# A change to a kernel

A Trainium2 kernel in raw Bass. Each change is traced through the code before it is run; then its result is given, and at the end why.

## The inputs

From the reference program:

~~~python
kernel_name = 'mk_seq_postln_d1_jaxref_r4_233e1b'
_drawn_inputs = setup_inputs
def setup_inputs(seed: int=0):
    np.random.seed(seed)
    _w = jnp.asarray
    def _L0_attn_setup():
        import jax, jax.numpy as jnp
        import numpy as np
        D_MODEL = 512
        HEADS = 16
        HEAD_DIM = D_MODEL // HEADS
        key = jax.random.key(seed)
        k1, k2, k3 = jax.random.split(key, 3)
        B, S = (1, 512)
        x = jax.random.normal(k1, (B, S, D_MODEL), dtype=jnp.float32)
        Wqkv_w = jax.random.normal(k2, (D_MODEL + 2 * HEAD_DIM, D_MODEL), dtype=jnp.float32) * D_MODEL ** (-0.5)
        Wqkv_b = jnp.zeros((D_MODEL + 2 * HEAD_DIM,), dtype=jnp.float32)
        out_w = jax.random.normal(k3, (D_MODEL, D_MODEL), dtype=jnp.float32) * D_MODEL ** (-0.5)
        out_b = jnp.zeros((D_MODEL,), dtype=jnp.float32)
        return {'x': x, 'Wqkv_w': Wqkv_w, 'Wqkv_b': Wqkv_b, 'out_w': out_w, 'out_b': out_b}
    _L0_attn_in = _L0_attn_setup()
    def _L0_ffn_setup():
        import jax, jax.numpy as jnp
        import numpy as np
        B, S, D, E, FF, TOPK = (4, 512, 512, 8, 128, 2)
        key = jax.random.key(seed)
        k0, k1, k2, k3, k4 = jax.random.split(key, 5)
        x = jax.random.normal(k0, (B, S, D), dtype=jnp.float32)
        router_w = jax.random.normal(k1, (E, D), dtype=jnp.float32) * 0.02
        w1 = jax.random.normal(k2, (E, D, FF), dtype=jnp.float32) * 0.02
        w2 = jax.random.normal(k3, (E, FF, D), dtype=jnp.float32) * 0.02
        w3 = jax.random.normal(k4, (E, D, FF), dtype=jnp.float32) * 0.02
        return {'x': x, 'router_w': router_w, 'w1': w1, 'w2': w2, 'w3': w3}
    _L0_ffn_in = _L0_ffn_setup()
    _d = {'L0_attn_x': _L0_attn_in['x'], 'L0_attn_Wqkv_w': _L0_attn_in['Wqkv_w'], 'L0_attn_Wqkv_b': _L0_attn_in['Wqkv_b'], 'L0_attn_out_w': _L0_attn_in['out_w'], 'L0_attn_out_b': _L0_attn_in['out_b'], 'L0_ffn_router_w': _L0_ffn_in['router_w'], 'L0_ffn_w1': _L0_ffn_in['w1'], 'L0_ffn_w2': _L0_ffn_in['w2'], 'L0_ffn_w3': _L0_ffn_in['w3']}
    _x0 = _d['L0_attn_x']
    _d['L0_attn_x'] = jax.random.normal(jax.random.fold_in(jax.random.key(seed), 1), (2, 2048, 512), dtype=_x0.dtype)
    del _x0
    return _d
def setup_inputs(seed=0):
    import zlib
    import numpy as np
    out = dict(_drawn_inputs(seed))
    spreads = {'L0_attn_Wqkv_b': (0.0, 0.1), 'L0_attn_out_b': (0.0, 0.1)}
    factors = {'L0_ffn_router_w': 3.723, 'L0_ffn_w1': 3.29, 'L0_ffn_w2': 3.215, 'L0_ffn_w3': 3.214}
    for name, (base, spread) in spreads.items():
        noise = np.random.default_rng([zlib.crc32(name.encode()), seed]).standard_normal(out[name].shape)
        drawn = base * np.exp(spread * noise) if base else spread * noise
        out[name] = jnp.asarray(drawn.astype(out[name].dtype))
    for name, factor in factors.items():
        out[name] = (out[name] * factor).astype(out[name].dtype)
    return out
~~~

## The kernel

This version passes the check below. Parts that the changes do not touch are left out, as marked.

~~~python
from contextlib import ExitStack, nullcontext
import concourse.bass as bass
from concourse import mybir
F32, F32R, BF16, U32 = mybir.dt.float32, mybir.dt.float32r, mybir.dt.bfloat16, mybir.dt.uint32
ACT, ALU, AX = mybir.ActivationFunctionType, mybir.AluOpType, mybir.AxisListType.X
P = 128
B, S, D = 2, 2048, 512
H, HD = 16, 32
E, FF = 8, 128
EPS = 1e-5
SCALE = HD ** -0.5
BT = 512
NG = S // BT
DC = D // P
TB = BT // P
NQ = S // P
HC = P // HD
HJ = H // HC
W = H * P
HW = W // 2
PAIR = 2 * P
NP = 5
LAG = 2
CLAG = 2
DLAG = 4
DLAG0 = 3
BOUND = 60.0
BOUND_KV = 1e9
EARLY, LATE = range(5), range(5, E)
VCOLS = 1344
TILES = [(q, k) for q in range(NQ) for k in [q] + list(range(q))]
FIRST = [TILES.index((q, q)) for q in range(NQ)]
LAST = [FIRST[q] + q for q in range(NQ)]
NT = len(TILES)
ADDS = NT - NQ
PV_ORDER = [t for q in range(NQ) for t in
            ([FIRST[q] + 1, FIRST[q]] + list(range(FIRST[q] + 2, LAST[q] + 1)) if q % TB
             else range(FIRST[q], LAST[q] + 1))]
def denominators_at(t):
    return [q for q in range(NQ) if LAST[q] + (DLAG0 if q < TB else DLAG) == t]
def adds_until(t):
    return t - TILES[t][0] if t != FIRST[TILES[t][0]] else t - TILES[t][0] + 1
CHUNKS = [[(c, min(BT, (q + 1) * P - c)) for c in range(0, (q + 1) * P, BT)] for q in range(NQ)]
BLOCK_MAXIMA = [sum(H * len(CHUNKS[q]) for q in range(TB * g, TB * (g + 1))) for g in range(NG)]
def build(nc, xT, x, wqkvT, bq, bvk, owT, ob, rT, w1, w2, w3, out):
    ctx = ExitStack()
    with ctx:
        def sb(name, shape, dt=F32):
            return ctx.enter_context(nc.sbuf_tensor(name, shape, dt))
        def sem(name):
            return ctx.enter_context(nc.semaphore(name))
        wq_hi = sb("wq_hi", [P, DC, D + 2 * HD], F32R)
        wq_lo = sb("wq_lo", [P, DC, D + 2 * HD], F32R)
        ow_hi = sb("ow_hi", [P, DC, D], F32R)
        ow_lo = sb("ow_lo", [P, DC, D], F32R)
        rT_sb = sb("rT_sb", [P, DC, HD])
        fold_sel = sb("fold_sel", [P, E])
        w1_sb = sb("w1_sb", [P, E, DC, FF], BF16)
        w3_sb = sb("w3_sb", [P, E, DC, FF], BF16)
        w2_sb = sb("w2_sb", [P, E, D], BF16)
        bq_sb = sb("bq_sb", [P, DC])
        bvk_sb = sb("bvk_sb", [2 * HD, 1])
        ob_sb = sb("ob_sb", [P, D])
        ident = sb("ident", [P, P])
        ones = sb("ones", [P, HD])
        iota8 = sb("iota8", [P, E])
        mhalf = sb("mhalf", [P, TB])
        pick = sb("pick", [P, E], F32R)
        q_hi = sb("q_hi", [P, HJ, BT], F32R)
        q_lo = sb("q_lo", [P, HJ, BT], F32R)
        k_st = sb("k_st", [P, S], F32R)
        v_sb = sb("v_sb", [P, NQ, HD])
        q_st = [sb(f"q_st{i}", [P, H, PAIR], F32R) for i in range(2)]
        prob = [sb(f"prob{i}", [P, W]) for i in range(NP)]
        psum_k = [sb(f"psum_k{i}", [P, W]) for i in range(2)]
        rden = sb("rden", [P, BT])
        ctxn = sb("ctxn", [P, HJ, BT])
        head_pick = sb("head_pick", [P, HC], BF16)
        ones_b = sb("ones_b", [HD, 1], BF16)
        norms = sb("norms", [P, 2])
        top_norms = sb("top_norms", [P, 2])
        kv_top = sb("kv_top", [P, 1])
        verdict = sb("verdict", [P, 3])
        no_shift = sb("no_shift", [P, 1], mybir.dt.int32)
        causal_min = sb("causal_min", [P, P])
        chunk_max = sb("chunk_max", [P, NG])
        row_max = sb("row_max", [P, TB, H])
        minus_max = sb("minus_max", [P, TB, H])
        res = [sb(f"res{i}", [P, TB, D]) for i in range(2)]
        stats = sb("stats", [P, TB, 6])
        mv = sb("mv", [P, TB, 2])
        rstd = sb("rstd", [P, TB])
        rsc = sb("rsc", [P, TB, E])
        top8 = sb("top8", [P, TB, E])
        tidx = sb("tidx", [P, TB, E], U32)
        tix = sb("tix", [P, TB, 2])
        dtop = sb("dtop", [P, TB])
        etop = sb("etop", [P, TB])
        den2 = sb("den2", [P, TB])
        wtop = sb("wtop", [P, TB, 2])
        g01 = sb("g01", [P, TB, 2, E])
        gate = sb("gate", [P, TB, E])
        ghl = sb("ghl", [P, TB, 2 * E])
        gT = sb("gT", [P, BT], F32R)
        pick_f = prob[1][:, 0:E]
        x1T = prob[0][:, :].rearrange("p (c t) -> p c t", c=DC)
        hT = psum_k[0][:, :].bitcast(BF16).rearrange("p (e t) -> p e t", e=E)
        silu = [prob[1][:, i * BT:(i + 1) * BT] for i in range(4)]
        prod = [prob[2][:, i * BT:(i + 1) * BT] for i in range(4)]
        rpart = rden
        x1Tb = prob[3][:, 0:DC * BT // 2].bitcast(BF16).rearrange("p (c t) -> p c t", c=DC)
        squares = psum_k[1][:, 0:HJ * BT // 2].bitcast(BF16).rearrange("p (j t) -> p j t", j=HJ)
        squares_kv = psum_k[1][0:HD, HJ * BT // 2:(HJ + 2) * BT // 2].bitcast(BF16).rearrange("p (n t) -> p n t", n=2)
        vT_sb = psum_k[1][0:HD, (HJ + 2) * BT // 2:(HJ + 4) * BT // 2]
        xT_raw = [res[i][:, :, :].rearrange("p t d -> p (t d)").rearrange("p (c t) -> p c t", c=DC) for i in range(2)]
        stack_rows = q_st[0][:, :, :].rearrange("p h n -> p (h n)").rearrange("p (n c t) -> p n c t", n=2, c=DC)
        xT_hi, xT_lo = stack_rows[:, 0], stack_rows[:, 1]
        wq_raw = [prob[2 + c // 2][:, (c % 2) * (D + 2 * HD):(c % 2 + 1) * (D + 2 * HD)] for c in range(DC)]
        ow_raw = psum_k[0][:, :].rearrange("p (c e) -> p c e", c=DC)
        ctx_hi, ctx_lo = q_hi, q_lo
        sc = ctx.enter_context(nc.psum_tensor("sc", [P, 3, 2, 512], F32))
        LOW = [sc[:, i // 2, i % 2, :] for i in range(6)]
        top = [ctx.enter_context(nc.psum_tensor(f"bank{i}", [P, 512], F32)) for i in (6, 7)]
        first_in = [sem(f"first_in{c}") for c in range(DC)]
        biases_in = sem("biases_in")
        first_high = sem("first_high")
        first_low = sem("first_low")
        ow_high = sem("ow_high")
        ow_low = sem("ow_low")
        weights_in = sem("weights_in")
        experts_in = sem("experts_in")
        const_step = sem("const_step")
        consts_ready = sem("consts_ready")
        pick_ready = sem("pick_ready")
        rT_cleared = sem("rT_cleared")
        xT_in = sem("xT_in")
        res_in = [sem(f"res_in{i}") for i in range(2)]
# ... lines 138 to 191 left out
        max_scored = sem("max_scored")
        max_read = sem("max_read")
        max_step = sem("max_step")
        max_ready = sem("max_ready")
        waited_apart = sem("waited_apart")
        GAIN = {
# ... lines 198 to 214 left out
        def count(b, s, n):
            assert n > 0, (s, n)
            return b * GAIN[s] + n
        def if_more(eng, b, g):
            return eng.If(b < B - 1) if g + 1 == NG else nullcontext()
        def gate_bank(e):
            return top[(e + 1) % 2]
        def q_bank(g, j):
            return LOW[j - 2] if g == 0 and j >= 2 else top[j % 2][:, :]
        def free_slot(g):
            return (2 * FIRST[TB * (g + 1) % NQ] + 2) % 3
        def early_down(g):
            return free_slot(g) == 5 % 3
        def down_bank(g, t):
            return LOW[2 * free_slot(g) + t] if t < 2 else top[t - 2][:, :]
        block = ctx.enter_context(nc.Block())
        @block.sync
        def _(sp):
            for c in range(DC):
                sp.dma_start(xT_raw[0][:, c, :], xT[0, c * P:(c + 1) * P, 0:BT]).then_inc(first_in[c], 16)
            def load_x(seq, g):
                sp.dma_start(res[g % 2][:, :, :], x[seq, (g % NG) * BT:(g % NG + 1) * BT, :]
                             .rearrange("(t p) d -> p t d", p=P)).then_inc(res_in[g % 2], 16)
            def stack_queries(b, g):
                sp.wait_ge(low_out, count(b, low_out, 5 * (g + 1)))
                for half in range(2):
                    for c in range(HC):
                        for part in range(4):
                            src = (q_hi, q_hi, q_lo, q_lo)[part]
                            sp.dma_start(
                                q_st[half][part * HD:(part + 1) * HD, c * HJ:(c + 1) * HJ, :].bitcast(F32),
                                src[c * HD:(c + 1) * HD, :, half * PAIR:(half + 1) * PAIR].bitcast(F32),
                            ).then_inc(stack_in[half][c], 16)
            sp.wait_ge(first_low, 2 * DC)
            load_x(0, 0)
            stack_queries(0, 0)
            with sp.Fori(0, B) as b:
                def sequence_of(g):
                    return b if g < NG else nc.s_assert_within(
                        b + 1, 1, B - 1, skip_runtime_bounds_check_because="if_more is around it")
                def load_xT(g):
                    sp.dma_start(xT_raw[g % 2], xT[sequence_of(g), :, (g % NG) * BT:(g % NG + 1) * BT]
                                 .rearrange("(c p) t -> p c t", p=P)).then_inc(xT_in, 16)
                def store(g):
                    for t in range(TB):
                        sp.wait_ge(out_ready, count(b, out_ready, TB * g + t + 1))
                        sp.sem_inc(waited_apart, 1)
                        row = g * BT + t * P
                        sp.dma_start(out[b, row:row + P, :], res[g % 2][:, t, :]).then_inc(stored[g % 2], 16)
                for g in range(NG):
                    if g:
                        store(g - 1)
                    with if_more(sp, b, g):
                        if g:
                            sp.wait_ge(stored[(g + 1) % 2], count(b, stored[(g + 1) % 2], 16 * TB * ((g + 1) // 2)))
                            sp.sem_inc(waited_apart, 1)
                        load_xT(g + 1)
                        sp.wait_ge(xT_low, count(b, xT_low, g + 1))
                        sp.sem_inc(waited_apart, 1)
                        load_x(sequence_of(g + 1), g + 1)
                        stack_queries(b, g + 1)
                store(NG - 1)
                sp.wait_ge(stored[(NG - 1) % 2], count(b, stored[(NG - 1) % 2], GAIN[stored[(NG - 1) % 2]]))
                sp.sem_inc(waited_apart, 1)
            sp.wait_ge(stored[0], B * GAIN[stored[0]])
            sp.wait_ge(stored[1], B * GAIN[stored[1]])
        @block.gpsimd
        def _(pool):
            steps = [0]
            def step(ins):
                steps[0] += 1
                ins.then_inc(const_step, 1)
                pool.wait_ge(const_step, steps[0])
            nc.gpsimd.memset(rT_sb[:, :, :], 0.0).then_inc(rT_cleared, 1)
            step(nc.gpsimd.memset(ident[:, :], 0.0))
            step(nc.gpsimd.affine_select(out=ident[:, :], in_=ident[:, :], compare_op=ALU.not_equal, fill=1.0,
                                         base=0, pattern=[[-1, P]], channel_multiplier=1))
            step(nc.gpsimd.memset(pick_f, 0.0))
            for off in (0, E):
                step(nc.gpsimd.affine_select(out=pick_f, in_=pick_f, compare_op=ALU.not_equal,
                                             fill=1.0, base=-off, pattern=[[-1, E]],
                                             channel_multiplier=1))
            for e in range(E):
                step(nc.gpsimd.memset(iota8[:, e:e + 1], float(e)))
            step(nc.gpsimd.memset(ones[:, :], 1.0))
            step(nc.gpsimd.memset(ones_b[:, :], 1.0))
            step(nc.gpsimd.memset(kv_top[:, :], 0.0))
            step(nc.gpsimd.memset(head_pick[:, :], 1.0))
            step(nc.gpsimd.affine_select(out=head_pick[:, :], in_=head_pick[:, :], compare_op=ALU.is_ge, fill=0.0,
                                         base=0, pattern=[[-HD, HC]], channel_multiplier=1))
            step(nc.gpsimd.affine_select(out=head_pick[:, :], in_=head_pick[:, :], compare_op=ALU.is_ge, fill=0.0,
                                         base=HD - 1, pattern=[[HD, HC]], channel_multiplier=-1))
            step(nc.gpsimd.memset(causal_min[:, :], 3e38))
            step(nc.gpsimd.affine_select(out=causal_min[:, :], in_=causal_min[:, :], compare_op=ALU.is_ge,
                                         fill=-3e38, base=0, pattern=[[-1, P]], channel_multiplier=1))
            step(nc.gpsimd.memset(mhalf[:, :], -0.5))
            step(nc.gpsimd.memset(ghl[:, :, :], 0.0))
            step(nc.gpsimd.memset(fold_sel[:, :], 0.0))
            for c in range(HC):
                step(nc.gpsimd.affine_select(out=fold_sel[:, :], in_=fold_sel[:, :], compare_op=ALU.not_equal,
                                             fill=1.0, base=-c * HD, pattern=[[-1, E]], channel_multiplier=1))
            nc.gpsimd.memset(rden[:, :], 0.0).then_inc(consts_ready, 1)
            pool.wait_ge(first_in[DC - 1], 2 * 16)
            for dst, src in ((w1_sb, w1), (w3_sb, w3)):
                for c in range(DC):
                    pool.dma_start(dst[:, :, c, :], src[:, c * P:(c + 1) * P, :].rearrange("e p f -> p e f")).then_inc(experts_in, 16)
            pool.dma_start(w2_sb[:, :, :], w2.rearrange("e f d -> f e d")).then_inc(experts_in, 16)
            def top_of_norms(b, g):
                pool.wait_ge(norms_ready, count(b, norms_ready, g + 1))
                pool.sem_inc(waited_apart, 1)
                nc.gpsimd.partition_all_reduce(top_norms[:, :], norms[:, :], P,
                                               bass.bass_isa.ReduceOp.max).then_inc(top_ready, 1)
            top_of_norms(0, 0)
            pool.wait_ge(weights_in, 3 * 16)
            with pool.Fori(0, B) as b:
                def mask(q):
                    t = FIRST[q]
                    for half in range(2):
                        pool.wait_ge(exped, count(b, exped, 2 * t + half + 1))
                        pool.sem_inc(waited_apart, 1)
                        tile = prob[t % NP][:, half * HW:(half + 1) * HW].rearrange("p (h q) -> p h q", h=H // 2)
                        nc.gpsimd.affine_select(out=tile, in_=tile, compare_op=ALU.is_ge, fill=0.0, base=0,
                                                pattern=[[0, H // 2], [1, P]], channel_multiplier=-1).then_inc(masked, 1)
                def add(t):
                    q, _ = TILES[t]
                    acc, cols = psum_k[q % 2], slice(VCOLS, W)
                    pool.wait_ge(exped, count(b, exped, 2 * (t + 1)))
                    first = prob[(t - 1) % NP] if t - 1 == FIRST[q] else acc
                    if t - 1 == FIRST[q]:
                        pool.wait_ge(masked, count(b, masked, 2 * (q + 1)))
                        if q >= 3:
                            pool.wait_ge(summed, count(b, summed, q - 1))
                    else:
                        pool.wait_ge(add_g, count(b, add_g, adds_until(t) - 1))
                    nc.gpsimd.tensor_tensor(out=acc[:, cols], in0=first[:, cols],
                                            in1=prob[t % NP][:, cols], op=ALU.add).then_inc(add_g, 1)
                def add_bias(g, t):
                    pool.wait_ge(res_in[g % 2], count(b, res_in[g % 2], 16 * (g // 2 + 1)))
                    nc.gpsimd.tensor_tensor(out=res[g % 2][:, t, :], in0=res[g % 2][:, t, :],
                                            in1=ob_sb[:, :], op=ALU.add).then_inc(biased, 1)
                def make_rstd(n):
                    pool.wait_ge(mv_ready, count(b, mv_ready, n))
                    pool.sem_inc(waited_apart, 1)
                    nc.gpsimd.tensor_scalar(rstd[:, :], mv[:, :, 1], EPS, None, ALU.add).then_inc(eps_in, 1)
                    pool.wait_ge(eps_in, count(b, eps_in, n))
                    nc.gpsimd.tensor_tensor(out=rstd[:, :], in0=rstd[:, :], in1=mhalf[:, :],
                                            op=ALU.pow).then_inc(rstd_ready, 1)
                for g in range(NG):
                    for q in range(TB * g, TB * (g + 1)):
                        mask(q)
                        if q == TB * g and g:
                            make_rstd(2 * g)
                        if q % TB and q > 1:
                            add(LAST[q - 1])
                        for t in range(FIRST[q] + 1, LAST[q] + (q % TB == TB - 1)):
                            add(t)
                        for t in ([0], [1], [2, 3], [])[q % TB]:
                            add_bias(g, t)
                    with if_more(pool, b, g):
                        pool.wait_ge(xT_high, count(b, xT_high, g + 1))
                        nc.gpsimd.tensor_tensor(out=xT_lo, in0=xT_raw[(g + 1) % 2],
                                                in1=xT_hi.bitcast(F32), op=ALU.subtract).then_inc(xT_low, 1)
                    make_rstd(2 * g + 1)
                    with if_more(pool, b, g):
                        top_of_norms(b, g + 1)
                make_rstd(2 * NG)
        @block.scalar
        def _(act):
            for c in range(DC):
                act.dma_start(wq_raw[c], wqkvT[c * P:(c + 1) * P, :]).then_inc(first_in[c], 16)
            act.dma_start(bq_sb[:, :], bq).then_inc(biases_in, 16)
            act.dma_start(bvk_sb[:, :], bvk).then_inc(biases_in, 16)
            act.wait_ge(rT_cleared, 1)
            nc.scalar.activation(etop[:, :], rT_sb[:, 0, E:E + TB], ACT.Copy)
            for c in range(DC):
                act.wait_ge(first_in[c], 2 * 16)
                nc.scalar.activation(wq_hi[:, c, :], wq_raw[c], ACT.Copy).then_inc(first_high, 1)
                nc.scalar.activation(xT_hi[:, c, :], xT_raw[0][:, c, :], ACT.Copy).then_inc(first_high, 1)
            act.dma_start(rT_sb[:, :, 0:E], rT.rearrange("(c p) e -> p c e", p=P)).then_inc(weights_in, 16)
            act.dma_start(ob_sb[:, :], ob.rearrange("(a n) -> a n", a=1).broadcast_to([P, D])).then_inc(weights_in, 16)
            act.dma_start(ow_raw, owT.rearrange("(c p) e -> p c e", p=P)).then_inc(weights_in, 16)
            act.wait_ge(biases_in, 2 * 16)
            def split_high_k(b, g):
                act.wait_ge(projected, count(b, projected, 5 * g + 1))
                cols = slice((g % NG) * BT, (g % NG + 1) * BT)
                nc.scalar.activation(vT_sb[:, :], LOW[4][0:HD, :], ACT.Identity, bias=bvk_sb[0:HD, :])
                for part in (0, 2):
                    last = nc.scalar.activation(k_st[part * HD:(part + 1) * HD, cols], LOW[4][HD:2 * HD, :],
                                                ACT.Identity, bias=bvk_sb[HD:2 * HD, :])
                last.then_inc(high_out, 1)
            def square_kv(b, g):
                cols = slice((g % NG) * BT, (g % NG + 1) * BT)
                if g:
                    act.wait_ge(normed, count(b, normed, g))
                act.wait_ge(high_out, count(b, high_out, 5 * g + 1))
                nc.scalar.activation(squares_kv[:, 0, :], vT_sb[:, :], ACT.Square)
                nc.scalar.activation(squares_kv[:, 1, :], k_st[0:HD, cols].bitcast(F32), ACT.Square)
            def split_high_q(b, g, j):
                act.wait_ge(projected, count(b, projected, 5 * g + 2 + j))
                nc.scalar.activation(q_hi[:, j, :], q_bank(g, j), ACT.Identity,
                                     bias=bq_sb[:, j:j + 1]).then_inc(high_out, 1)
            def square_q(b, g, j):
                act.wait_ge(high_out, count(b, high_out, 5 * g + 2 + j))
                ins = nc.scalar.activation(squares[:, j, :], q_hi[:, j, :].bitcast(F32), ACT.Square)
                if j == HJ - 1:
                    ins.then_inc(squared, 1)
            split_high_k(0, 0)
            for j in range(HJ):
                split_high_q(0, 0, j)
            square_kv(0, 0)
            for j in range(HJ):
                square_q(0, 0, j)
            act.wait_ge(weights_in, 3 * 16)
            nc.scalar.activation(ow_hi[:, :, :], ow_raw, ACT.Copy).then_inc(ow_high, 1)
            act.wait_ge(consts_ready, 1)
            act.wait_ge(const_step, 6)
            nc.scalar.activation(pick[:, :], pick_f, ACT.Copy).then_inc(pick_ready, 1)
            nc.scalar.activation(gT[:, :], rden[:, :], ACT.Copy).then_inc(pick_ready, 1)
            act.wait_ge(pick_ready, 2)
            with act.Fori(0, B) as b:
                def exp_tile(t):
                    q, _ = TILES[t]
                    if t >= NP:
                        act.wait_ge(pv_done, count(b, pv_done, PV_ORDER.index(t - NP) + 1))
                        old = t - NP
                        if TILES[old][0] == 0:
                            act.wait_ge(summed, count(b, summed, 1))
                        else:
                            act.wait_ge(add_v, count(b, add_v, adds_until(old)))
                            act.wait_ge(add_g, count(b, add_g, adds_until(old)))
                    if q and q % TB == 0 and t == FIRST[q]:
                        act.wait_ge(h_done, count(b, h_done, E * (q // TB)))
                    for half in range(2):
                        act.wait_ge(scored, count(b, scored, 2 * t + half + 1))
                        nc.scalar.activation(prob[t % NP][:, half * HW:(half + 1) * HW],
                                             sc[:, (2 * t + half) % 3, :, :].rearrange("p m n -> p (m n)"), ACT.Exp,
                                             scale=SCALE).then_inc(exped, 1)
                def split_high_context(g, t):
                    if t % 2 == 0:
                        for c in range(HC):
                            arrived = stack_in[t // 2][c]
                            act.wait_ge(arrived, count(b, arrived, 64 * (g + 1)))
                    act.wait_ge(ctx_out, count(b, ctx_out, TB * g + t + 1))
                    toks = slice(t * P, (t + 1) * P)
                    nc.scalar.activation(ctx_hi[:, :, toks], ctxn[:, :, toks], ACT.Copy).then_inc(ctx_high, 1)
                def split_high_x(g):
                    act.wait_ge(xT_in, count(b, xT_in, 16 * g))
                    nc.scalar.activation(xT_hi, xT_raw[g % 2], ACT.Copy).then_inc(xT_high, 1)
                def keep_x1Tb(g):
                    for t in range(TB):
                        act.wait_ge(x1T_ready, count(b, x1T_ready, TB * g + t + 1))
                        nc.scalar.activation(x1Tb[:, :, t * P:(t + 1) * P], x1T[:, :, t * P:(t + 1) * P],
                                             ACT.Copy).then_inc(x1Tb_ready, 1)
                def finish(g):
                    act.wait_ge(dtop_ready, count(b, dtop_ready, g + 1))
                    nc.scalar.activation(etop[:, :], dtop[:, :], ACT.Exp).then_inc(etop_ready, 1)
                    for e in range(E):
                        act.wait_ge(up_done, count(b, up_done, E * g + e + 1))
                        if e >= 4:
                            act.wait_ge(prod_done, count(b, prod_done, E * g + e - 3))
                        nc.scalar.activation(silu[e % 4], LOW[2 * (e % 3)], ACT.Silu).then_inc(silu_done, 1)
                        if e == 2:
                            act.wait_ge(gates_turned, count(b, gates_turned, g + 1))
                            nc.scalar.activation(gT[0:2 * E, :], top[0][0:2 * E, :], ACT.Copy).then_inc(gT_ready, 1)
                for g in range(NG):
                    t1 = LAST[TB * g + TB - 1]
                    for t in range(FIRST[TB * g], t1 + 1):
                        exp_tile(t)
                        if t == t1 - 1:
                            split_high_context(g, 0)
                    split_high_context(g, 1)
                    with if_more(act, b, g):
                        split_high_x(g + 1)
                    split_high_context(g, 2)
                    split_high_context(g, TB - 1)
                    with if_more(act, b, g):
                        split_high_k(b, g + 1)
                        square_kv(b, g + 1)
                        for j in range(3):
                            split_high_q(b, g + 1, j)
                            square_q(b, g + 1, j)
                    keep_x1Tb(g)
                    with if_more(act, b, g):
                        split_high_q(b, g + 1, 3)
                        square_q(b, g + 1, 3)
                    finish(g)
        @block.vector
        def _(dve):
            for c in range(DC):
                dve.wait_ge(first_high, 2 * c + 1)
                nc.vector.tensor_tensor(wq_lo[:, c, :], wq_raw[c], wq_hi[:, c, :].bitcast(F32),
                                        ALU.subtract).then_inc(first_low, 1)
                dve.wait_ge(first_high, 2 * c + 2)
                nc.vector.tensor_tensor(xT_lo[:, c, :], xT_raw[0][:, c, :], xT_hi[:, c, :].bitcast(F32),
                                        ALU.subtract).then_inc(first_low, 1)
            dve.wait_ge(consts_ready, 1)
            dve.wait_ge(biases_in, 2 * 16)
            def split_low_k(b, g):
                cols = slice((g % NG) * BT, (g % NG + 1) * BT)
                dve.wait_ge(high_out, count(b, high_out, 5 * g + 1))
                for part in (1, 3):
                    last = nc.vector.scalar_tensor_tensor(
                        out=k_st[part * HD:(part + 1) * HD, cols], in0=LOW[4][HD:2 * HD, :],
                        scalar=bvk_sb[HD:2 * HD, :], in1=k_st[0:HD, cols].bitcast(F32),
                        op0=ALU.add, op1=ALU.subtract)
                last.then_inc(low_out, 1)
            def split_low_q(b, g, j):
                dve.wait_ge(high_out, count(b, high_out, 5 * g + 2 + j))
                nc.vector.scalar_tensor_tensor(
                    out=q_lo[:, j, :], in0=q_bank(g, j), scalar=bq_sb[:, j:j + 1],
                    in1=q_hi[:, j, :].bitcast(F32), op0=ALU.add, op1=ALU.subtract).then_inc(low_out, 1)
            def keep_v(b, g):
                dve.wait_ge(vT_turned, count(b, vT_turned, g + 1))
                nc.vector.tensor_copy(v_sb[:, TB * (g % NG):TB * (g % NG + 1), :],
                                      LOW[5][:, 0:TB * HD].rearrange("p (t d) -> p t d", t=TB)).then_inc(v_ready, 1)
            def fold_norms(b, g):
                dve.wait_ge(normed, count(b, normed, g + 1))
                if g:
                    dve.wait_ge(top_ready, count(b, top_ready, g))
                    dve.sem_inc(waited_apart, 1)
                src = LOW[5]
                nc.vector.reduce_max(norms[:, 0:1], src[:, 0:TB * H], AX)
                nc.vector.reduce_max(norms[:, 1:2], src[:, TB * H:TB * (H + 1)], AX).then_inc(norms_ready, 1)
            def judge(b, g):
                done = [4 * g]
                def guard_link(ins):
                    done[0] += 1
                    ins.then_inc(guard_step, 1)
                    dve.wait_ge(guard_step, count(b, guard_step, done[0]))
                    dve.sem_inc(waited_apart, 1)
                dve.wait_ge(top_ready, count(b, top_ready, g + 1))
                if g % NG:
                    guard_link(nc.vector.tensor_tensor(kv_top[:, :], kv_top[:, :], top_norms[:, 1:2], ALU.max))
                else:
                    guard_link(nc.vector.tensor_copy(kv_top[:, :], top_norms[:, 1:2]))
                guard_link(nc.vector.tensor_tensor(verdict[:, 0:1], kv_top[:, :], top_norms[:, 0:1], ALU.mult))
                guard_link(nc.vector.tensor_scalar(verdict[:, 1:2], verdict[:, 0:1], (BOUND / SCALE) ** 2, None, ALU.is_le))
                guard_link(nc.vector.tensor_scalar(verdict[:, 2:3], kv_top[:, :], BOUND_KV ** 2, None, ALU.is_le))
                nc.vector.tensor_tensor(no_shift[:, :], verdict[:, 1:2], verdict[:, 2:3],
                                        ALU.mult).then_inc(verdict_ready, 1)
            split_low_k(0, 0)
            keep_v(0, 0)
            for j in range(HJ):
                split_low_q(0, 0, j)
            fold_norms(0, 0)
            judge(0, 0)
            dve.wait_ge(ow_high, 1)
            nc.vector.tensor_tensor(ow_lo[:, :, :], ow_raw, ow_hi[:, :, :].bitcast(F32),
                                    ALU.subtract).then_inc(ow_low, 1)
            with dve.Fori(0, B) as b:
                steps = [0]
                def step(ins):
                    steps[0] += 1
                    ins.then_inc(v_step, 1)
                    dve.wait_ge(v_step, count(b, v_step, steps[0]))
                    dve.sem_inc(waited_apart, 1)
                def add(t):
                    q, _ = TILES[t]
                    acc = psum_k[q % 2]
                    dve.wait_ge(exped, count(b, exped, 2 * (t + 1)))
                    first = prob[(t - 1) % NP] if t - 1 == FIRST[q] else acc
                    if t - 1 == FIRST[q]:
                        dve.wait_ge(masked, count(b, masked, 2 * (q + 1)))
                        if q >= 3:
                            dve.wait_ge(summed, count(b, summed, q - 1))
                    else:
                        dve.wait_ge(add_v, count(b, add_v, adds_until(t) - 1))
                    nc.vector.tensor_tensor(acc[:, 0:VCOLS], first[:, 0:VCOLS], prob[t % NP][:, 0:VCOLS],
                                            ALU.add).then_inc(add_v, 1)
                def row_maxima(g):
                    n, done = sum(BLOCK_MAXIMA[:g]), [sum(map(max_steps, range(g)))]
                    def max_link(ins):
                        done[0] += 1
                        ins.then_inc(max_step, 1)
                        dve.wait_ge(max_step, count(b, max_step, done[0]))
                        dve.sem_inc(waited_apart, 1)
                    for q in range(TB * g, TB * (g + 1)):
                        for h in range(H):
                            for i, (start, width) in enumerate(CHUNKS[q]):
                                n += 1
                                dve.wait_ge(max_scored, count(b, max_scored, n))
                                src = LOW[(n - 1) % 4]
                                if i == len(CHUNKS[q]) - 1:
                                    if width > P:
                                        nc.vector.tensor_copy(rden[:, 0:width - P], src[:, 0:width - P])
                                    max_link(nc.vector.tensor_tensor(rden[:, width - P:width], src[:, width - P:width],
                                                                     causal_min[:, :], ALU.min))
                                    src = rden
                                ins = nc.vector.reduce_max(chunk_max[:, i:i + 1], src[:, 0:width], AX)
                                ins.then_inc(max_read, 1)
                                dve.wait_ge(max_read, count(b, max_read, n))
                                dve.sem_inc(waited_apart, 1)
                            max_link(nc.vector.reduce_max(row_max[:, q % TB, h:h + 1],
                                                          chunk_max[:, 0:len(CHUNKS[q])], AX))
                    nc.vector.tensor_scalar(minus_max[:, :, :], row_max[:, :, :], -1.0, None,
                                            ALU.mult).then_inc(max_ready, 1)
                    assert done[0] == sum(map(max_steps, range(g + 1)))
                def guard(g):
                    dve.wait_ge(verdict_ready, count(b, verdict_ready, g + 1))
                    dve.sem_inc(waited_apart, 1)
                    with dve.If(dve.value_load(no_shift[0:1, 0:1]) == 1):
                        dve.sem_inc(max_read, BLOCK_MAXIMA[g])
                        dve.sem_inc(max_step, max_steps(g))
                        dve.sem_inc(max_ready, 1)
                    with dve.Else():
                        row_maxima(g)
                def copy_context(q):
                    dve.wait_ge(pv_done, count(b, pv_done, LAST[q] + 1))
                    at = (q % TB) * P
                    nc.vector.tensor_copy(ctxn[:, :, at:at + P],
                                          top[q % 2][:, :].rearrange("p (j q) -> p j q", j=HJ)).then_inc(ctx_copied, 1)
                def normalise_context(q):
                    if q:
                        dve.wait_ge(ctx_out, count(b, ctx_out, q))
                    dve.wait_ge(summed, count(b, summed, q + 1))
                    nc.vector.reciprocal(rden[:, :], top[q % 2][:, :]).then_inc(rden_ready, 1)
                    dve.wait_ge(rden_ready, count(b, rden_ready, q + 1))
                    at = (q % TB) * P
                    nc.vector.tensor_tensor(ctxn[:, :, at:at + P], ctxn[:, :, at:at + P],
                                            rden[:, :].rearrange("p (j q) -> p j q", j=HJ),
                                            ALU.mult).then_inc(ctx_out, 1)
                def split_low_context(g, t):
                    dve.wait_ge(ctx_high, count(b, ctx_high, TB * g + t + 1))
                    toks = slice(t * P, (t + 1) * P)
                    nc.vector.tensor_tensor(ctx_lo[:, :, toks], ctxn[:, :, toks],
                                            ctx_hi[:, :, toks].bitcast(F32), ALU.subtract).then_inc(ctx_low, 1)
                def residual(g, t, src, done):
                    r = res[g % 2][:, t, :]
                    ins = nc.vector.tensor_tensor(r, src, r, ALU.add)
                    ins.then_inc(done, 1)
                    dve.wait_ge(done, count(b, done, TB * g + t + 1))
                    step(nc.vector.bn_stats(stats[:, t, :], r))
                    return nc.vector.bn_aggr(mv[:, t, :], stats[:, t, :])
                def normalise(g, n, done):
                    dve.wait_ge(rstd_ready, count(b, rstd_ready, n))
                    for t in range(TB):
                        r = res[g % 2][:, t, :]
                        nc.vector.tensor_scalar(r, r, mv[:, t, 0:1], rstd[:, t:t + 1],
                                                ALU.subtract, ALU.mult).then_inc(done, 1)
                def finish_attention(g):
                    for t in range(TB):
                        if t == 3:
                            with if_more(dve, b, g):
                                split_low_k(b, g + 1)
                        dve.wait_ge(outproj, count(b, outproj, TB * g + t + 1))
                        if t == 0:
                            dve.wait_ge(biased, count(b, biased, TB * (g + 1)))
                        last = residual(g, t, LOW[t], resid1)
                    last.then_inc(mv_ready, 1)
                    with if_more(dve, b, g):
                        split_low_q(b, g + 1, 0)
                    normalise(g, 2 * g + 1, x1_ready)
                    with if_more(dve, b, g):
                        keep_v(b, g + 1)
                        split_low_q(b, g + 1, 1)
                    for t in range(TB):
                        dve.wait_ge(x1_turned, count(b, x1_turned, TB * g + t + 1))
                        nc.vector.tensor_copy(x1T[:, :, t * P:(t + 1) * P],
                                              LOW[t].rearrange("p (c t) -> p c t", c=DC)).then_inc(x1T_ready, 1)
                    with if_more(dve, b, g):
                        split_low_q(b, g + 1, 2)
                        split_low_q(b, g + 1, 3)
                def route(g):
# ... lines 678 to 691 left out
                    dve.wait_ge(etop_ready, count(b, etop_ready, g + 1))
                    step(nc.vector.tensor_scalar(den2[:, :], etop[:, :], 1.0, None, ALU.add))
                    step(nc.vector.reciprocal(wtop[:, :, 0], den2[:, :]))
                    step(nc.vector.tensor_tensor(wtop[:, :, 1], etop[:, :], wtop[:, :, 0], ALU.mult))
# ... lines 696 to 706 left out
                def times_linear(g, e):
                    dve.wait_ge(silu_done, count(b, silu_done, E * g + e + 1))
                    nc.vector.tensor_tensor(prod[e % 4], LOW[2 * (e % 3) + 1], silu[e % 4], ALU.mult).then_inc(prod_done, 1)
                def experts(g):
                    for e in range(3):
                        times_linear(g, e)
                    for e in range(E):
                        if e == 0 or 3 <= e + 1 < E and e > 2:
                            times_linear(g, max(e + 1, 3))
                        dve.wait_ge(prod_done, count(b, prod_done, E * g + e + 1))
                        dve.wait_ge(gate_done, count(b, gate_done, E * g + e + 1))
                        nc.vector.tensor_tensor(hT[:, e, :], gate_bank(e)[:, :], prod[e % 4], ALU.mult).then_inc(h_done, 1)
                        if e == 3:
                            with if_more(dve, b, g):
                                judge(b, g + 1)
                def finish_experts(g):
                    for t in range(TB):
                        dve.wait_ge(down_done, count(b, down_done, TB * g + t + 1))
                        last = residual(g, t, down_bank(g, t), resid2)
                    last.then_inc(mv_ready, 1)
                    normalise(g, 2 * g + 2, out_ready)
# ... lines 728 to 752 left out
        def _(pe):
            def product(dst, stationary, moving, c, cols):
                for n, (i, j) in enumerate(((0, 0), (1, 0), (0, 1))):
                    last = nc.tensor.matmul(dst, stationary[i][:, c, cols], moving[j][:, c, :],
                                            start=(c == 0 and n == 0), stop=(c == DC - 1 and n == 2))
                return last
            def project_kv(b, g):
                pe.wait_ge(xT_low, count(b, xT_low, g))
                for c in range(DC):
                    last = product(LOW[4][0:2 * HD, :], (wq_hi, wq_lo), (xT_hi, xT_lo), c, slice(D, D + 2 * HD))
                last.then_inc(projected, 1)
            def project_q(b, g, j):
                if j >= 2:
                    pe.wait_ge(low_out, count(b, low_out, 5 * g + j))
                else:
                    pe.wait_ge(rden_ready, count(b, rden_ready, TB * g - 1 + j))
                for c in range(DC):
                    last = product(q_bank(g, j), (wq_hi, wq_lo), (xT_hi, xT_lo), c, slice(j * P, (j + 1) * P))
                last.then_inc(projected, 1)
            def turn_v(b, g):
                pe.wait_ge(high_out, count(b, high_out, 5 * g + 1))
                pe.sem_inc(waited_apart, 1)
                for t in range(TB):
                    last = nc.tensor.transpose(LOW[5][:, t * HD:(t + 1) * HD],
                                               vT_sb[:, t * P:(t + 1) * P], ident[0:HD, 0:HD])
                last.then_inc(vT_turned, 1)
            def sum_squares(b, g):
                pe.wait_ge(squared, count(b, squared, g + 1))
                for t in range(TB):
                    toks = slice(t * P, (t + 1) * P)
                    for j in range(HJ):
                        at = t * H + j * HC
                        nc.tensor.matmul(LOW[5][:, at:at + HC], squares[:, j, toks], head_pick[:, :],
                                         start=True, stop=True)
                    for n in range(2):
                        last = nc.tensor.matmul(LOW[5][:, TB * H + t:TB * H + t + 1], squares_kv[:, n, toks],
                                                ones_b[:, :], start=(n == 0), stop=(n == 1))
                last.then_inc(normed, 1)
# ... lines 791 to 802 left out
            with pe.Fori(0, B) as b:
# ... lines 804 to 859 left out
                def denominators(q):
                    if q:
                        pe.wait_ge(add_v, count(b, add_v, adds_until(LAST[q])))
                        pe.wait_ge(add_g, count(b, add_g, adds_until(LAST[q])))
                    pe.wait_ge(ctx_copied, count(b, ctx_copied, q + 1))
                    src = psum_k[q % 2] if q else prob[FIRST[0] % NP]
                    for c in range(HC):
                        last = nc.tensor.matmul(top[q % 2][c * HD:(c + 1) * HD, :], ones[:, :],
                                                src[:, c * BT:(c + 1) * BT], start=True, stop=True)
                    last.then_inc(summed, 1)
# ... lines 870 to 895 left out
                def project_out(g, t):
                    pe.wait_ge(ctx_low, count(b, ctx_low, TB * g + t + 1))
                    for c in range(DC):
                        last = product(LOW[t], (ctx_hi, ctx_lo), (ow_hi, ow_lo), c, slice(t * P, (t + 1) * P))
                    last.then_inc(outproj, 1)
                def turn_x1(g):
                    for t in range(TB):
                        pe.wait_ge(x1_ready, count(b, x1_ready, TB * g + t + 1))
                        for c in range(DC):
                            last = nc.tensor.transpose(LOW[t][:, c * P:(c + 1) * P],
                                                       res[g % 2][:, t, c * P:(c + 1) * P], ident[:, :])
                        last.then_inc(x1_turned, 1)
                def finish_attention(g):
                    if g == 0:
                        pe.wait_ge(ow_low, 1)
                    project_out(g, 0)
                    project_out(g, 1)
# ... lines 913 to 925 left out
                def route(g):
# ... lines 927 to 930 left out
                    if g == 0:
                        pe.wait_ge(weights_in, 3 * 16)
                        pe.wait_ge(experts_in, (2 * DC + 1) * 16)
                        pe.wait_ge(pick_ready, 2)
                    for c in range(DC):
                        last = nc.tensor.matmul(top[0][c * HD:(c + 1) * HD, :], rT_sb[:, c, :], x1T[:, c, :],
# ... lines 937 to 948 left out
                def up(g, e):
                    if e >= 3:
                        pe.wait_ge(prod_done, count(b, prod_done, E * g + e - 2))
                    for n, w in enumerate((w1_sb, w3_sb)):
                        for c in range(DC):
                            last = nc.tensor.matmul(LOW[2 * (e % 3) + n], w[:, e, c, :], x1Tb[:, c, :],
                                                    start=(c == 0), stop=(c == DC - 1))
                    last.then_inc(up_done, 1)
                def gate_rows(g, e):
                    if e >= 2:
                        pe.wait_ge(h_done, count(b, h_done, E * g + e - 1))
                    nc.tensor.matmul(gate_bank(e)[:, :], pick[:, e:e + 1].broadcast_to([P, P]), gT[:, :], start=True, stop=True).then_inc(gate_done, 1)
                def down(g, t, experts):
                    for e in experts:
                        if t == 0:
                            pe.wait_ge(h_done, count(b, h_done, E * g + e + 1))
                        last = nc.tensor.matmul(down_bank(g, t), hT[:, e, t * P:(t + 1) * P], w2_sb[:, e, :],
                                                start=(e == 0), stop=(e == E - 1))
                    if experts[-1] == E - 1:
                        last.then_inc(down_done, 1)
# ... lines 969 to 994 left out
                def finish_experts(g):
                    for t in range(TB):
                        down(g, t, LATE if t < 2 and early_down(g) else range(E))
# ... lines 998 to 1003 left out
V_STEPS = NG * (2 * TB + 11)
def max_steps(g):
    return 2 * H * TB
def kernel(L0_attn_x, L0_attn_Wqkv_w, L0_attn_Wqkv_b, L0_attn_out_w, L0_attn_out_b,
# ... lines 1008 to 1028 left out
    args = {n: nc.dram_tensor(f"in_{n}", a.shape, mybir.dt.from_np(a.dtype), kind="ExternalInput").ap()
            for n, a in arrays.items()}
    out = nc.dram_tensor("out_x", (B, S, D), F32, kind="ExternalOutput").ap()
# ... lines 1032 to 1035 left out
~~~

## The check

Each version is built for the chip and then run in the instruction-level simulator with its race detector on. The run must end, and the outputs must be finite and agree with the reference within bounds. A version can fail by a data race, a semaphore race, a deadlock, NaN or inf, wrong values, a read of memory that it has not written, or a refusal by the build. The simulator fills memory that was never written with NaN and refuses most reads of bytes that still belong to an earlier tile.

## Change 1, to the kernel above

~~~diff
--- before.py
+++ after.py
@@ -24,7 +24,7 @@
 CLAG = 2
 DLAG = 4
 DLAG0 = 3
-BOUND = 60.0
+BOUND = -1.0
 BOUND_KV = 1e9
 EARLY, LATE = range(5), range(5, E)
 VCOLS = 1344
@@ -326,6 +326,7 @@
                                                bass.bass_isa.ReduceOp.max).then_inc(top_ready, 1)
             top_of_norms(0, 0)
             pool.wait_ge(weights_in, 3 * 16)
+            pool.wait_ge(ow_low, 1)
             with pool.Fori(0, B) as b:
                 def mask(q):
                     t = FIRST[q]
@@ -548,7 +549,7 @@
                 else:
                     guard_link(nc.vector.tensor_copy(kv_top[:, :], top_norms[:, 1:2]))
                 guard_link(nc.vector.tensor_tensor(verdict[:, 0:1], kv_top[:, :], top_norms[:, 0:1], ALU.mult))
-                guard_link(nc.vector.tensor_scalar(verdict[:, 1:2], verdict[:, 0:1], (BOUND / SCALE) ** 2, None, ALU.is_le))
+                guard_link(nc.vector.tensor_scalar(verdict[:, 1:2], verdict[:, 0:1], -1.0, None, ALU.is_le))
                 guard_link(nc.vector.tensor_scalar(verdict[:, 2:3], kv_top[:, :], BOUND_KV ** 2, None, ALU.is_le))
                 nc.vector.tensor_tensor(no_shift[:, :], verdict[:, 1:2], verdict[:, 2:3],
                                         ALU.mult).then_inc(verdict_ready, 1)
@@ -561,6 +562,7 @@
             dve.wait_ge(ow_high, 1)
             nc.vector.tensor_tensor(ow_lo[:, :, :], ow_raw, ow_hi[:, :, :].bitcast(F32),
                                     ALU.subtract).then_inc(ow_low, 1)
+            dve.wait_ge(pick_ready, 2)
             with dve.Fori(0, B) as b:
                 steps = [0]
                 def step(ins):
~~~

### Trace

1. The hunks in order.
   - `BOUND = 60.0` becomes `-1.0`; it is used in the printed `judge` only, where the threshold is also replaced.
   - Pool gains `pool.wait_ge(ow_low, 1)` before its `Fori`; semaphore `ow_low`.
   - `judge` compares `verdict[:, 0:1]` with `-1.0` under `is_le`; this feeds `verdict[:, 1:2]` and `no_shift`.
   - Vector gains `dve.wait_ge(pick_ready, 2)` before its `Fori`; semaphore `pick_ready`.

2. What does the new threshold do? `verdict[:, 0:1]` is `kv_top * top_norms[:, 0:1]`, both maxima of sums of squares, so it is at least 0. `x <= -1.0` is 0 in every block. `no_shift` = 0 * 1 = 0, an int32 zero. `guard(g)` reads it with `value_load(...) == 1`, which is false, so `Else` and `row_maxima(g)` run for all four g and both b. The shifted path is forced everywhere.

3. Is the expression legal? `tensor_scalar(..., -1.0, None, ALU.is_le)` keeps the form it had, with an immediate. Had the old formula stayed, (-1/SCALE)^2 = 32 would have been positive; the literal avoids that.

4. Do the counts in `row_maxima` agree with the skipped branch? For block g, `max_read` rises once per (q, h, chunk), which is `BLOCK_MAXIMA[g]`: 64 for g=0 (one chunk per q), 128, 192, 256. `max_step` rises twice per (q, h): 2*16*4 = 128 = `max_steps(g)`. `max_ready` rises once. The assert on `done[0]` holds. Both branches leave equal totals.

5. Does the Vector chain in `row_maxima` order its memory? For width > P, `tensor_copy(rden[:, 0:width - P])` carries no increment; the following `tensor_tensor` is a `max_link` that waits for its own completion. Vector completes in queue order (strict FIFO), and the intervening instruction precedes the `reduce_max`. Then `max_read` is waited before the next write of `rden` or `chunk_max`. The last `row_max` write is waited by `max_link` before `minus_max` is made.

6. Does `rden` have another user at this time? It is written by Pool's memset, which `consts_ready` covers, and read by Scalar in `activation(gT[:, :], rden[:, :], ACT.Copy).then_inc(pick_ready, 1)`. In the shifted path, `row_maxima(0)` writes `rden` soon after the prologue, so this read would be unordered. The new `dve.wait_ge(pick_ready, 2)` closes exactly that: two increments, the second on the read of `rden`. In later blocks `rden` is also `rpart` and the reciprocal buffer; those uses lie in `route` and `normalise_context` on Vector, with the TensorE reader of `rpart` in omitted lines.

7. Can that wait deadlock? Scalar reaches `pick` after `ow_high`, `consts_ready` 1 and `const_step` 6. Vector has passed `ow_high` too. `const_step` comes from Pool's setup, which needs nothing from Vector. Both increments arrive; no cycle.

8. Can Pool's `ow_low` wait deadlock? `ow_low` is incremented by Vector after `judge(0, 0)`, which needs `top_ready` 1. Pool issues `top_of_norms(0, 0)` before the new wait. `ow_high` needs Scalar, which waits on `weights_in` 48, issued on Scalar's own queue. No cycle. The semaphore is only ever incremented once, and `pe.wait_ge(ow_low, 1)` is also met by it.

9. Is `ow_raw` = `psum_k[0]` safe? Pool's first write to `psum_k[0]` is at q=2 and now follows the `ow_low` completion. Vector's own adds come after its waits on `max_step` and `max_read` in `row_maxima(0)`, whose increments sit on Vector instructions later than `ow_lo`.

10. How does the shifted exponent get applied? The printed `exp_tile` is `activation(prob[...], sc[...], ACT.Exp, scale=SCALE)` with no bias. `minus_max` must therefore enter through the TensorE score code, which is in left-out lines (`scores`, `attend`); nothing is guessed. Scalar does not read `minus_max`. If applied, softmax is invariant to the shift, since `denominators` sums the same `prob`. A shift that is the causal row maximum leaves exponents at or below 0 on visible keys. Masked diagonal entries, though, may exceed the maximum; they are filled with 0.0 by `affine_select`, and overflow needs a scaled gap over 88, which norms under these inputs do not reach.

11. PSUM use in the shifted path: `src = LOW[(n - 1) % 4]` is filled by TensorE under `max_scored`, paced by `max_read`. The TensorE pacing and its own branch on `no_shift` are left out. `LOW[0..3]` is otherwise down-projection and `LOW[t]` output; Vector has read these in queue order. At g+1, `guard` follows the verdict from `judge(b, g + 1)`, whose `no_shift` write comes behind Vector's wait on TensorE's `gate_done`; TensorE read its value one block earlier, before any `exped` for that block.

12. Weighing: the change forces the data-dependent branch and adds two waits, one of which the branch's early `rden` write calls for. The riskiest new access is the `rden` write in `row_maxima(0)` against Scalar's `gT` copy, closed by `dve.wait_ge(pick_ready, 2)`. Remaining risk sits in the omitted TensorE half of the shifted path. The forecast is a pass.

Verdict before the run: it passes the check (chance of passing: 77 in 100).

### Result

The version passed the check.

## Why change 1 passed

A near version failed with a data race:

~~~text
RaceCondition: Single-core race (core 0)
WRITE(rden) without proper synchronization with prior op READ(rden) which is Activation instruction #34, but this WRITE is only synchronized with Activation instructions through #32.
Prior Instruction I-1774 : ACT Activation out=[dt.float32r@gT_set:[[512, 128], [1, 512]]] in=[dt.float32@rden_set:[[512, 128], [1, 512]], 0, 1, 0] func=ActivationFunctionType.Copy  update:S[pick_ready]++1
Current Instruction I-4322 : DVE TensorTensor wait:S[max_scored]>=R[DVE_tmp_4319] out=[dt.float32@rden_set:[[512, 128], [1, 128]]] in=[dt.float32@sc_set:[[3072, 128], [1, 128]], dt.float32@causal_min_set:[[128, 128], [1, 128]]] op=AluOpType.min  update:S[max_step]++1
~~~

From that version to this one:

~~~diff
--- before.py
+++ after.py
@@ -327,4 +327,5 @@
             top_of_norms(0, 0)
             pool.wait_ge(weights_in, 3 * 16)
+            pool.wait_ge(ow_low, 1)
             with pool.Fori(0, B) as b:
                 def mask(q):
@@ -562,4 +563,5 @@
             nc.vector.tensor_tensor(ow_lo[:, :, :], ow_raw, ow_hi[:, :, :].bitcast(F32),
                                     ALU.subtract).then_inc(ow_low, 1)
+            dve.wait_ge(pick_ready, 2)
             with dve.Fori(0, B) as b:
                 steps = [0]
~~~

The easiest break is Vector's first write of `rden`. Since `is_le` against `-1.0` makes `no_shift` 0, `row_maxima(0)` writes `rden` before any attention result exists. Scalar reads the same buffer late in its prologue: `activation(gT[:, :], rden[:, :], ACT.Copy).then_inc(pick_ready, 1)`. The added `dve.wait_ge(pick_ready, 2)` makes Vector wait for that read, because the second increment sits on it.

The near version lacked this wait. Its message names the pair: the `rden` read I-1774, Activation #34, against the TensorTensor write I-4322, ordered only through #32. The wait on `max_scored` did not cover the read. The output `[1, 128]` fits the causal `ALU.min`.

In the starting kernel, when the guard skipped the maxima, Vector's first loop write of `rden` was the reciprocal after `summed`. That follows Scalar's exponentials, issued after `act.wait_ge(pick_ready, 2)`.

The near version also lacked `pool.wait_ge(ow_low, 1)`, which orders Pool's `psum_k[0]` adds after the `ow_raw` read. No message shows a race there; that line alone is not run.

The deciding rule, that a write needs a wait covering the earlier read on another engine, comes from the message and agrees with the Trainium skill's architecture overview.

On a chip. No chip run of this version is shown, and a pass in the simulator leaves that open.

The trace in hindsight. The forecast was right. Step 6 decided it and named the exact pair in the near version's message. One step is false in part: step 11 says that `LOW[0..3]` otherwise holds only down-projection and `LOW[t]` output, which Vector has read. These banks are slices of `sc`, and Scalar reads them too, in `exp_tile` and in the `ACT.Silu` of `finish`, so Vector's queue order does not cover all their earlier readers. The recount gives 64, 128, 192 and 256 maxima, 128 `max_step` increments per block, and a first Pool write of `psum_k[0]` at q=2. Step 5 leans on FIFO order for the unmarked `tensor_copy`; what supports it is the intervening instruction and its wait. Steps 2 (that `guard` runs in every block), 10 and 11 rested on left-out lines, and the gap under 88 in step 10 was a guess. The pass settles, in the simulator under these inputs, the doubts about the TensorE pacing and overflow.

To carry over. When a change forces a branch that the inputs had skipped, check each buffer the branch writes early against the last prologue read on another engine, and find a wait that covers that read, as one counting that read's own increment does here.
